# A change to a kernel

A Trainium2 kernel in raw Bass for eight cores. Each change is traced through the code before it is run; then its result is given, and at the end why.

## The inputs

From the reference program:

~~~python
kernel_name = 'mk_cond_seq_d4_seqx_r4_31fcd0'
~~~

The reference program's inputs, by name, type and shape, before any split over the cores:

~~~text
x: float32 [16, 256, 256]
cond_2048: float32 [16, 512]
mask_BxSx1_fk1: float32 [16, 256, 1]
mask_BxS_ff1: float32 [16, 256]
mask_BxS_ik0: int32 [16, 256]
L0_cond_ln_w: float32 [256]
L0_cond_ln_b: float32 [256]
L0_cond_Wq: float32 [256, 256]
L0_cond_bq: float32 [256]
L0_cond_Wk: float32 [256, 256]
L0_cond_bk: float32 [256]
L0_cond_Wv: float32 [256, 256]
L0_cond_bv: float32 [256]
L0_cond_W_emb: float32 [512, 512]
L0_cond_b_emb: float32 [512]
L0_cond_ln2_w: float32 [256]
L0_cond_ln2_b: float32 [256]
L0_cond_W_out: float32 [256, 256]
L0_cond_b_out: float32 [256]
L1_cond_norm_w: float32 [256]
L1_cond_norm_b: float32 [256]
L1_cond_q_w: float32 [256, 256]
L1_cond_q_b: float32 [256]
L1_cond_k_w: float32 [256, 256]
L1_cond_k_b: float32 [256]
L1_cond_v_w: float32 [256, 256]
L1_cond_v_b: float32 [256]
L1_cond_emb_w: float32 [512, 512]
L1_cond_emb_b: float32 [512]
L1_cond_sb_norm_w: float32 [256]
L1_cond_sb_norm_b: float32 [256]
L1_cond_out_w: float32 [256, 256]
L1_cond_out_b: float32 [256]
L2_cond_norm_scale: float32 [256]
L2_cond_norm_bias: float32 [256]
L2_cond_Wq: float32 [256, 256]
L2_cond_bq: float32 [256]
L2_cond_Wk: float32 [256, 256]
L2_cond_bk: float32 [256]
L2_cond_Wv: float32 [256, 256]
L2_cond_bv: float32 [256]
L2_cond_film_emb_W: float32 [512, 512]
L2_cond_film_emb_b: float32 [512]
L2_cond_film_norm_scale: float32 [256]
L2_cond_film_norm_bias: float32 [256]
L2_cond_film_out_W: float32 [256, 256]
L2_cond_film_out_b: float32 [256]
L3_cond_ln_g: float32 [256]
L3_cond_ln_b: float32 [256]
L3_cond_ada_w: float32 [768, 512]
L3_cond_ada_b: float32 [768]
L3_cond_in_proj_w: float32 [1024, 256]
L3_cond_conv_w: float32 [512, 4]
L3_cond_conv_b: float32 [512]
L3_cond_x_proj_w: float32 [96, 512]
L3_cond_dt_proj_w: float32 [512, 64]
L3_cond_dt_proj_b: float32 [512]
L3_cond_A_log: float32 [512, 16]
L3_cond_D_param: float32 [512]
L3_cond_out_proj_w: float32 [256, 512]
~~~

## The kernel

This version passes the check below. Parts that the changes do not touch are left out, as marked.

~~~python
from contextlib import ExitStack
import numpy as np
import concourse.bass as bass
from concourse import mybir
F32 = mybir.dt.float32
BF16 = mybir.dt.bfloat16
I32 = mybir.dt.int32
ALU = mybir.AluOpType
ACT = mybir.ActivationFunctionType
AX = mybir.AxisListType
P = 128
CORES = 8
B, T, D = 2, 256, 256
# ... lines 14 to 19 left out
LANES = range(B)
# ... lines 21 to 28 left out
SH = HEADS[1]
DH = D // SH
HG = 4
GROUPS_OF_HEADS = SH // HG
HEAD_ROWS = P // HG
MAX_ROW, MASK_ROW = DH, DH + 1
PADDED = GROUPS_OF_HEADS * P
VW = 32
VECTORS = tuple((f"{n}{l}", FT) for l in range(3) for n in ("ln_w", "ln_b")) \
    + (("bk0", FT), ("bk2", FT), ("bq1", GROUPS_OF_HEADS), ("bk1", GROUPS_OF_HEADS)) \
# ... lines 39 to 44 left out
    def __init__(self, sem, per=1):
        self.sem, self.per = sem, per
    def nth(self, step, n):
        return step * self.per + n
def wait(eng, signal, step, n=1):
    eng.wait_ge(signal.sem, signal.nth(step, n))
# ... lines 51 to 61 left out
class Persistent:
    def __init__(self, nc, ctx):
        def sb(name, shape, dt=F32):
            return ctx.enter_context(nc.sbuf_tensor(name, shape, dt))
# ... lines 66 to 85 left out
def attention_layers(nc, a, keep):
    used = []
    with ExitStack() as ctx:
        def sb(name, shape, dt=F32):
            return ctx.enter_context(nc.sbuf_tensor(name, shape, dt))
# ... lines 91 to 104 left out
        keep2_raw = sb("keep2_raw", [P, B * TT], I32)
        keep2 = sb("keep2", [P, B * TT])
        keep_row = [col["keep0"], col["keep1"], keep2[:]]
# ... lines 108 to 123 left out
        k_feats = lanes("k_feats", [P, FT, T])
        k_negmax = lanes("k_negmax", [P, FT])
        k_sum = lanes("k_sum", [P, FT])
        k_rows = lanes("k_rows", [P, TT, D])
        q_rows = lanes("q_rows", [P, TT, D])
        q_max = lanes("q_max", [P, TT * max(HEADS)])
        q_rsum = lanes("q_rsum", [P, TT * max(HEADS)])
        q_feats = lanes("q_feats", [P, FT, T])
        v_rows = lanes("v_rows", [P, TT, D])
        v_bias = lanes("v_bias", [P, TT, D])
        att = lanes("att", [P, FT, P])
        y = lanes("y", [P, TT, D])
        mask_pad = lanes("mask_pad", [P, T])
        k_pad = lanes("k_pad", [P, GROUPS_OF_HEADS, T])
        q_pad = lanes("q_pad", [P, GROUPS_OF_HEADS, T])
        negmax = lanes("negmax", [P, TT, GROUPS_OF_HEADS, P])
        flat = [t[:].rearrange(pattern) for t, pattern in
                ((emb_w[0], "p k n -> p (k n)"), (w[0], "p k m n -> p (k m n)"), (emb_w[1], "p k n -> p (k n)"))]
        warm = sb("warm", [P, TT])
        v_heads = lanes("v_heads", [P, TT, SH, VW])
        probs = [t[:, at:at + HG * T].rearrange("p (h s t) -> p h s t", h=HG // 2, s=TT)
                 for t, at in ((flat[0], HG * T), (flat[1], HG * T), (flat[2], 0), (flat[2], HG * T))]
        y_heads = [flat[p][:, 0:HG * T].rearrange("p (g t) -> p g t", t=T) for p in LANES]
        y_rsum = lanes("y_rsum", [P, TT * SH])
        bank_a = [ctx.enter_context(nc.psum_tensor(f"bank_a_{p}", [P, 1024], F32)) for p in LANES]
        bank_b = [ctx.enter_context(nc.psum_tensor(f"bank_b_{p}", [P, 1024], F32)) for p in LANES]
        banks = [bank_a, bank_b]
        def upper(bank):
            return bank[:, 512:1024]
        emb_bank = [upper(bank) for bank in (bank_b[1], bank_a[0], bank_b[1], bank_a[0])]
        emb_ps = [upper(bank)[:, 0:2 * FT * B].rearrange("p (m b) -> p m b", b=B)
# ... lines 155 to 166 stand in the diff
            return bank[:, 0:TT * D].rearrange("p (t f) -> p t f", t=TT)
        def by_group(bank):
            return bank[:].rearrange("p (g t) -> p g t", g=GROUPS_OF_HEADS)
        def by_pair(bank):
            return bank[:].rearrange("p (h s t) -> p h s t", h=HG // 2, s=TT)
        h_turn = [[by_feat(bank_a[1]), by_feat(upper(bank_a[1]))] if l == 1 else [by_feat(bank_a[p]) for p in LANES]
                  for l in range(3)]
        h_out = [[by_row(bank_b[0]), by_row(upper(bank_b[0]))] if l == 1 else [by_row(bank_b[p]) for p in LANES]
                 for l in range(3)]
        def by_head(rows_tile, heads):
            return rows_tile.rearrange("p t (h e) -> p (t h) e", h=heads)
        def x_lane(p):
            return x[:, p * TT:(p + 1) * TT, :]
        x_in = [sem(f"x_in{p}") for p in LANES]
        vec_in, cond_in, mask_in = sem("vec_in"), sem("cond_in"), [sem(f"mask_in{l}") for l in range(3)]
        w_in = [sem(f"w_in{l}") for l in range(3)]
        w0_in = [sem("w0_qk_in"), sem("w0_vo_in")]
        emb_in = [sem(f"emb_in{l}") for l in range(4)]
        gate_b_in = sem("gate_b_in")
        made, ident_made, filled, keep_made = sem("made"), sem("ident_made"), sem("filled"), sem("keep_made")
        eps_added = [sem(f"eps_added_{p}") for p in LANES]
        cond_ready, emb_rowed, emb_copied, emb_done, mod_step = (
            sem(n) for n in ("cond_ready", "emb_rowed", "emb_copied", "emb_done", "mod_step"))
        pad_made = signals("pad_made")
        gate_done, gate_ready, rate_step = (sem(n) for n in ("gate_done", "gate_ready", "rate_step"))
        N_FILLS = 3 * B
        x_stats, x_rstd, x_normed = signals("x_stats"), signals("x_rstd"), signals("x_normed")
        x_turned, feats_ready = signals("x_turned"), signals("feats_ready")
        v_done, v_read, v_ready = signals("v_done"), signals("v_read"), signals("v_ready")
        y_ready, y_stats, y_rstd, y_normed = signals("y_ready"), signals("y_stats"), signals("y_rstd"), signals("y_normed")
        h_turned, h_ready, out_done = signals("h_turned"), signals("h_ready"), signals("out_done")
# ... lines 198 to 208 left out
        key_done, key_ready, query_done, query_ready = (
            signals(n) for n in ("key_done", "key_ready", "query_done", "query_ready"))
        raw_done, max_ready = signals("raw_done"), signals("max_ready")
        max_turned, query_shifted = signals("max_turned"), signals("query_shifted")
        scores_done, exp_ready, pv_done = signals("scores_done"), signals("exp_ready"), signals("pv_done")
        yh_ready, yh_turned, y_inverted = signals("yh_ready"), signals("yh_turned"), signals("y_inverted")
# ... lines 215 to 231 left out
        MOD_STEPS = 5
# ... lines 233 to 252 left out
        def tensor_begin(pe, l):
            for p in LANES:
                wait(pe, x_normed[p], l)
                turn_rows(pe, by_feat(bank_a[p]), rows[p], x_turned[p])
# ... lines 257 to 262 left out
        def tensor_end(pe, l):
            for p in LANES:
                turn_normed_y(pe, l, p)
            if l == 0:
                stay_warm(pe, upper(bank_a[1]), ident, 4)
            for p in LANES:
                project_h(pe, l, p)
        def tensor_linear(pe, l):
            i, v_first = LINEAR_STEP[l], l == 2
            for p in LANES:
                wait(pe, feats_ready[p], l)
                project_feats(pe, bank_b[p], feats[p], w[l][:, :, K, :], k_done[p])
            for p in LANES:
                project_rows(pe, by_row(bank_a[p]), feats[p], w[l][:, :, Q, :], q_done[p])
            if l == 0:
                pe.wait_ge(w0_in[1], 16)
            else:
                pe.wait_ge(mod_step, 3 * MOD_STEPS)
            for p in LANES:
                project_rows(pe, by_row(upper(bank_a[p])), feats[p], w[l][:, :, V, :], v_done[p])
            if l == 0:
                embed_rows(pe, 0)
            for p in LANES:
                wait(pe, k_normed[p] if v_first else k_exp[p], 0 if v_first else i)
                for t in range(TT):
                    for f in range(FT):
                        last = pe.transpose(by_row(bank_b[p])[:, t, f * P:(f + 1) * P],
# ... lines 290 to 292 left out
            turn_rows(pe, by_feat(upper(bank_b[0])), q_rows[0], q_turned[0])
            att_w, att_x = (v_rows, k_rows) if v_first else (k_rows, v_rows)
            for p in LANES:
                wait(pe, v_ready[p], l)
                wait(pe, k_ready[p], i)
                for f in range(FT):
                    for t in range(TT):
                        last = pe.matmul(bank_a[p][:, f * P:(f + 1) * P], att_w[p][:, t, f * P:(f + 1) * P],
                                         att_x[p][:, t, f * P:(f + 1) * P], start=(t == 0), stop=(t == TT - 1))
                last.then_inc(att_done[p].sem, 1)
            wait(pe, q_exp[1], i)
            turn_rows(pe, by_feat(upper(bank_b[1])), q_rows[1], q_turned[1])
            for p in LANES:
                wait(pe, att_ready[p], i)
                wait(pe, q_ready[p], i)
                for t in range(TT):
                    for f in range(FT):
                        last = pe.matmul(by_row(bank_b[p])[:, t, f * P:(f + 1) * P], q_feats[p][:, f, t * P:(t + 1) * P],
                                         att[p][:, f, :], start=True, stop=True)
                last.then_inc(y_done[p].sem, 1)
            if l == 0:
                embed_columns(pe, 0)
            else:
                embed_rows(pe, 3)
                embed_columns(pe, 3)
                embed_gate(pe)
        PAIRS_OF_HEADS = SH // 2
        def project_padded(pe, p, target, n, done, halves):
            for g in range(2 * halves[0], 2 * halves[-1] + 2):
                for k in range(FT):
                    last = pe.matmul(by_group(target[p])[:, g, :], w_pad[:, k, 1 - n, g * P:(g + 1) * P], feats[p][:, k, :],
                                     start=(k == 0), stop=(k == FT - 1))
                if g % 2 == 1:
                    last.then_inc(done[p].sem, 1)
        def head_rows(tile, j, g):
            return tile[j * HEAD_ROWS:(j + 1) * HEAD_ROWS, g, :]
        def scores(pe, slots, left, right, g, done):
            for half in range(TT):
                for j in range(HG):
                    last = pe.matmul(by_pair(slots[j // 2])[:, j % 2, half, :],
# ... lines 333 to 347 stand in the diff
            if free > PAIRS_OF_HEADS:
                wait(pe, exp_ready[1], 0, free - PAIRS_OF_HEADS)
            elif free > 0:
                wait(pe, exp_ready[0], 0, free)
            scores(pe, [score_ring[(n + i) % len(score_ring)] for i in range(2)], k_pad[p], q_pad[p], g, scores_done[p])
        def turn_max(pe, p):
            wait(pe, max_ready[p], 0, PAIRS_OF_HEADS)
            for g in range(GROUPS_OF_HEADS):
                for half in range(TT):
                    last = pe.transpose(by_group(max_slot[p])[:, g, half * P:(half + 1) * P], negmax[p][:, half, g, :], ident[:])
            last.then_inc(max_turned[p].sem, 1)
        def weigh_values(pe, p, g):
            wait(pe, exp_ready[p], 0, 2 * g + 2)
            for half in range(TT):
                for j in range(HG):
                    last = pe.matmul(by_group(head_slot)[j * VW:(j + 1) * VW, g, :], v_heads[p][:, half, g * HG + j, :],
                                     probs[score_unit(p, 2 * g + j // 2) % len(probs)][:, j % 2, half, :],
                                     start=(half == 0), stop=(half == TT - 1))
            last.then_inc(pv_done[p].sem, 1)
        def turn_heads(pe, p):
            wait(pe, yh_ready[p], 0)
            for t in range(TT):
                for g in range(SH // HG):
                    last = pe.transpose(turn_slot[p][:, (t * 4 + g) * P:(t * 4 + g + 1) * P],
                                        y_heads[p][:, g, t * P:(t + 1) * P], ident[:])
            last.then_inc(yh_turned[p].sem, 1)
# ... lines 374 to 401 stand in the diff
            wait(pe, query_shifted[0], 0)
            wait(pe, max_ready[1], 0, PAIRS_OF_HEADS - 2)
            key_scores(pe, 0, 0)
            turn_max(pe, 1)
            for p in LANES:
                for g in range(GROUPS_OF_HEADS):
                    if g + 1 < GROUPS_OF_HEADS:
                        key_scores(pe, p, g + 1)
                    elif p == 0:
                        key_scores(pe, 1, 0)
                    if g == 0:
                        if p == 0:
                            wait(pe, query_shifted[1], 0)
                        else:
                            wait(pe, yh_ready[0], 0)
                    if p == 1 and g + 1 == GROUPS_OF_HEADS:
                        turn_heads(pe, 0)
                    weigh_values(pe, p, g)
            turn_heads(pe, 1)
            for p in LANES:
                turn_normed_y(pe, l, p)
                project_h(pe, l, p)
            embed_rows(pe, 2)
            embed_columns(pe, 2)
        def scalar_begin(act, l):
            for p in LANES:
                wait(act, x_turned[p], l)
                for f in range(FT):
                    last = act.activation(feats[p][:, f, :], by_feat(bank_a[p])[:, f, :], ACT.Identity,
                                          bias=col[f"ln_b{l}"][:, f:f + 1], scale=col[f"ln_w{l}"][:, f:f + 1])
                last.then_inc(feats_ready[p].sem, 1)
        def scalar_end(act, l):
            act.wait_ge(mod_step, MOD_STEPS * (l + 1))
# ... lines 435 to 440 left out
        def scalar_linear(act, l):
# ... lines 442 to 453 left out
            for p in LANES:
                wait(act, k_turned[p], i)
                act.activation(k_rows[p][:], by_row(bank_b[p]), ACT.Copy).then_inc(k_ready[p].sem, 1)
            wait(act, q_shifted[1], i)
            act.activation(q_rows[1][:], q_rows[1][:], ACT.Exp).then_inc(q_exp[1].sem, 1)
            for p in LANES:
                wait(act, q_turned[p], i)
                act.activation(q_feats[p][:], by_feat(upper(bank_b[p])), ACT.Copy).then_inc(q_ready[p].sem, 1)
            if l == 0:
                act.activation(keep.decay_rate[:], col["a_log"], ACT.Exp).then_inc(rate_step, 1)
            act.activation(warm[:], keep.eps[:], ACT.Silu)
        def copy_rows(act, l):
            act.wait_ge(emb_rowed, l + 1)
            last = act.activation(emb_rows[l][:, 0:2 * D], emb_bank[l], ACT.Copy)
            if l == 3:
                last = act.activation(emb_rows[l][:, 2 * D:3 * D], gate_bank[:, 0:D], ACT.Copy)
            last.then_inc(emb_copied, 1)
        def scalar_softmax(act):
            for p in LANES:
                for g in range(GROUPS_OF_HEADS):
                    wait(act, query_done[p], 0, g // 2 + 1)
                    act.activation(q_pad[p][:, g, :], by_group(query_slot[p])[:, g, :], ACT.Identity,
                                   bias=col["bq1"][:, g:g + 1]).then_inc(query_ready[p].sem, 1)
            act.activation(warm[:], keep.eps[:], ACT.Exp)
            for p in LANES:
                for u in range(PAIRS_OF_HEADS):
                    n = score_unit(p, u)
                    wait(act, scores_done[p], 0, u // 2 + 1)
                    if n >= PAIRS_OF_HEADS + len(probs):
                        wait(act, pv_done[1], 0, (u - len(probs)) // 2 + 1)
                    elif n >= len(probs):
# ... lines 485 to 490 stand in the diff
            n = MOD_STEPS * l
            dve.wait_ge(emb_done, l + 1)
            dve.tensor_tensor(emb[l][:], emb_ps[l], col[f"emb_b{l}"].unsqueeze(2).broadcast_to([P, 2 * FT, B]), ALU.add)\
               .then_inc(mod_step, 1)
            dve.wait_ge(mod_step, n + 1)
            dve.tensor_scalar(gain[l][:], emb[l][:, scale, :], 1.0, None, ALU.add).then_inc(mod_step, 1)
            dve.wait_ge(mod_step, n + 2)
            dve.tensor_tensor(keep.mod_scale[l][:], gain[l][:], col[f"mod_w{l}"].unsqueeze(2).broadcast_to([P, FT, B]),
                              ALU.mult).then_inc(mod_step, 1)
            dve.tensor_tensor(gain[l][:], gain[l][:], col[f"mod_b{l}"].unsqueeze(2).broadcast_to([P, FT, B]), ALU.mult)\
               .then_inc(mod_step, 1)
            dve.wait_ge(mod_step, n + 4)
            dve.tensor_tensor(keep.mod_shift[l][:], gain[l][:], emb[l][:, shift, :], ALU.add).then_inc(mod_step, 1)
        def row_stats(dve, p, source, done):
            for t in range(TT):
                dve.bn_stats(stats[p][:, t, :], source[:, t, :])
            dve.drain()
            for t in range(TT):
                last = dve.bn_aggr(mean_var[p][:, t, :], stats[p][:, t, :])
            last.then_inc(done.sem, 1)
        def row_norm(dve, p, l, source, rstd_done, done):
            wait(dve, rstd_done, l)
            for t in range(TT):
                last = dve.tensor_scalar(rows[p][:, t, :], source[:, t, :], mean_var[p][:, t, 0:1], rstd[p][:, t:t + 1],
                                         ALU.subtract, ALU.mult)
            last.then_inc(done.sem, 1)
        def gpsimd_bias(pool, l):
            for p in LANES:
                if l == 1 and p == 0:
                    wait(pool, key_ready[0], 0, 1)
                elif l == 2 and p == 0:
# ... lines 522 to 525 left out
                                   keep_row[l][:, p * TT:(p + 1) * TT].unsqueeze(2).broadcast_to([P, TT, D]), ALU.mult)\
                    .then_inc(bias_kept[p].sem, 1)
        def gpsimd_rstd(pool, l, after):
            for p in LANES:
                if after == "x":
                    row_rstd(pool, p, l, x_stats[p], x_rstd[p], 2 * l + 1)
                else:
                    row_rstd(pool, p, l, y_stats[p], y_rstd[p], 2 * l + 2)
        def row_rstd(pool, p, l, stats_done, done, nth):
            wait(pool, stats_done, l)
            pool.tensor_tensor(rstd[p][:], mean_var[p][:, :, 1], keep.eps[:], ALU.add).then_inc(eps_added[p], 1)
            pool.wait_ge(eps_added[p], nth)
            pool.tensor_tensor(rstd[p][:], rstd[p][:], keep.minus_half[:], ALU.pow).then_inc(done.sem, 1)
        def x_norms(dve, l):
            for p in LANES:
                row_norm(dve, p, l, x_lane(p), x_rstd[p], x_normed[p])
        def add_bias(dve, l):
            for p in LANES:
                dve.tensor_tensor(x_lane(p), x_lane(p), row[l]["b_out"].unsqueeze(1).broadcast_to([P, TT, D]), ALU.add)\
                   .then_inc(bias_added[p].sem, 1)
        def add_x(dve, l, p):
            wait(dve, out_done[p], l)
            wait(dve, bias_added[p], l)
            dve.tensor_tensor(x_lane(p), h_out[l][p], x_lane(p), ALU.add).then_inc(x_ready[p].sem, 1)
            if l < 2:
                wait(dve, x_ready[p], l)
                row_stats(dve, p, x_lane(p), x_stats[p])
        def vector_begin(dve):
            for p in LANES:
                dve.wait_ge(x_in[p], 16)
                row_stats(dve, p, x_lane(p), x_stats[p])
# ... lines 557 to 564 stand in the diff
                    row_norm(dve, p, l, y[p], y_rstd[p], y_normed[p])
            else:
                for p in LANES:
                    wait(dve, y_ready[p], l)
                    row_stats(dve, p, y[p], y_stats[p])
                for p in LANES:
                    row_norm(dve, p, l, y[p], y_rstd[p], y_normed[p])
                    if l == 0 and p == 0:
                        modulate(dve, 0)
            if l == 0:
                dve.wait_ge(rate_step, 1)
                dve.tensor_scalar(keep.decay_rate[:], keep.decay_rate[:], -1.0, None, ALU.mult).then_inc(rate_step, 1)
            if l == 2:
                modulate(dve, 3)
                dve.wait_ge(gate_done, 1)
                dve.wait_ge(gate_b_in, 16)
                dve.tensor_tensor(keep.gate[:], gate_ps, gate_b[:].unsqueeze(1).broadcast_to([P, B, D]), ALU.add)\
                   .then_inc(gate_ready, 1)
            if l != 1:
                add_bias(dve, l)
            add_x(dve, l, 0)
            add_x(dve, l, 1)
            if l < 2:
                x_norms(dve, l + 1)
        def vector_linear(dve, l):
            i, v_first, heads = LINEAR_STEP[l], l == 2, HEADS[l]
            dh = D // heads
# ... lines 592 to 597 stand in the diff
                    dve.tensor_scalar(mask_bias[p][:], key_mask[l][:, p, :], 1.0, 1e6, ALU.subtract, ALU.mult)\
                       .then_inc(mask_made[p].sem, 1)
                else:
                    dve.tensor_scalar(mask_bias[p][:], key_mask[l][:, p, :], 1.0, -1e30, ALU.is_equal, ALU.mult)\
                       .then_inc(mask_made[p].sem, 1)
            for p in LANES:
                wait(dve, k_done[p], i)
                wait(dve, mask_made[p], i)
                for f in range(FT):
                    last = dve.scalar_tensor_tensor(k_feats[p][:, f, :], by_feat(bank_b[p])[:, f, :],
                                                    col[f"bk{l}"][:, f:f + 1], mask_bias[p][:], ALU.add, ALU.add)
                last.then_inc(k_biased[p].sem, 1)
                wait(dve, k_biased[p], i)
                dve.tensor_reduce(k_negmax[p][:], k_feats[p][:], AX.X, ALU.max, negate=True).then_inc(k_masked[p].sem, 1)
            for p in LANES:
                wait(dve, q_done[p], i)
                dve.tensor_tensor(q_rows[p][:], by_row(bank_a[p]), row[l]["bq"].unsqueeze(1).broadcast_to([P, TT, D]),
                                  ALU.add).then_inc(q_read[p].sem, 1)
                wait(dve, q_read[p], i)
                dve.tensor_reduce(q_max[p][:, 0:n_q], by_head(q_rows[p][:], heads), AX.X, ALU.max)\
                   .then_inc(q_maxed[p].sem, 1)
                wait(dve, q_maxed[p], i)
                dve.tensor_tensor(by_head(q_rows[p][:], heads), by_head(q_rows[p][:], heads),
                                  q_max[p][:, 0:n_q].unsqueeze(2).broadcast_to([P, n_q, dh]), ALU.subtract)\
                   .then_inc(q_shifted[p].sem, 1)
                wait(dve, k_exp[p], i)
                dve.reciprocal(k_sum[p][:], k_sum[p][:]).then_inc(k_inverted[p].sem, 1)
                if v_first:
                    wait(dve, k_inverted[p], i)
                    for f in range(FT):
# ... lines 628 to 630 left out
            for p in LANES:
                wait(dve, v_done[p], l)
                wait(dve, bias_kept[p], l)
                for t in range(TT):
                    last = dve.scalar_tensor_tensor(v_rows[p][:, t, :], by_row(upper(bank_a[p]))[:, t, :],
# ... lines 636 to 638 left out
            for p in LANES:
                wait(dve, att_done[p], i)
                wait(dve, k_inverted[p], i)
                got = bank_a[p][:, 0:FT * P].rearrange("p (f e) -> p f e", e=P)
# ... lines 643 to 656 left out
            for p in LANES:
                wait(dve, y_done[p], i)
                wait(dve, q_inverted[p], i)
                dve.tensor_tensor(by_head(y[p][:], heads), by_head(by_row(bank_b[p]), heads),
                                  q_rsum[p][:, 0:n_q].unsqueeze(2).broadcast_to([P, n_q, dh]), ALU.mult)\
                   .then_inc(y_ready[p].sem, 1)
        def pad_key_mask(dve):
            dve.wait_ge(mask_in[1], 16 * B)
            for p in LANES:
                dve.tensor_scalar(mask_pad[p][:], mask_pad[p][:], 1.0, 1e6, ALU.subtract, ALU.mult).then_inc(pad_made[p].sem, 1)
        def vector_softmax(dve):
            l = 1
            def keys(p):
                wait(dve, pad_made[p], 0)
                for g in range(GROUPS_OF_HEADS):
                    wait(dve, key_done[p], 0, g // 2 + 1)
                    dve.scalar_tensor_tensor(k_pad[p][:, g, :], by_group(key_slot[p])[:, g, :], col["bk1"][:, g:g + 1],
                                             mask_pad[p][:], ALU.add, ALU.add).then_inc(key_ready[p].sem, 1)
            def maxima(p, g):
                wait(dve, raw_done[p], 0, g + 1)
                spots = negmax[p][:, :, g, :].rearrange("p s (j c) -> p j s c", c=HEAD_ROWS)[:, :, :, MAX_ROW]
                for i in range(2):
                    dve.tensor_reduce(spots[:, 2 * i:2 * i + 2, :], by_pair(raw_slot(p, 2 * g + i)), AX.X, ALU.max, negate=True)\
                       .then_inc(max_ready[p].sem, 1)
            def values(p):
                wait(dve, v_done[p], l)
                wait(dve, bias_kept[p], l)
                for t in range(TT):
                    last = dve.scalar_tensor_tensor(v_heads[p][:, t, :, 0:DH], by_row(value_slot[p])[:, t, :].rearrange("p (h e) -> p h e", e=DH),
                                                    keep_row[l][:, p * TT + t:p * TT + t + 1],
                                                    v_bias[p][:, t, :].rearrange("p (h e) -> p h e", e=DH), ALU.mult, ALU.add)
                last.then_inc(v_ready[p].sem, 1)
# ... lines 689 to 712 stand in the diff
            dve.reciprocal(y_rsum[p][:], got[:, :, DH:DH + 1].rearrange("p n e -> p (n e)")).then_inc(y_inverted[p].sem, 1)
            wait(dve, y_inverted[p], 0)
            dve.tensor_tensor(by_head(y[p][:], SH), got[:, :, 0:DH], y_rsum[p][:].unsqueeze(2)
                              .broadcast_to([P, TT * SH, DH]), ALU.mult).then_inc(y_ready[p].sem, 1)
        with nc.Block() as block:
            @block.sync
            def _(sp):
                for p in LANES:
                    sp.dma_start(x_lane(p), a["x"][p].rearrange("(t p) d -> p t d", p=P)).then_inc(x_in[p], 16)
                for first in (Q, V):
                    sp.dma_start(w[0][:, :, first:first + 2, :],
                                 a["w"][0][:, first:first + 2, :].rearrange("(k p) m n -> p k m n", p=P)).then_inc(w0_in[first // 2], 16)
                    if first == Q:
                        sp.dma_start(key_mask[0][:], a["mask"][0].partition_broadcast(P)).then_inc(mask_in[0], 16)
                        sp.dma_start(row_store[0][:], a["rows"][0].partition_broadcast(P)).then_inc(w_in[0], 16)
                sp.dma_start(emb_w[0][:], k_tiles(a["emb_w"][0])).then_inc(emb_in[0], 16)
                sp.dma_start(w_pad[:], a["w1_padded"].rearrange("(k p) m n -> p k m n", p=P)).then_inc(w_in[1], 16)
                sp.dma_start(w_vo[:], a["w1_vo"].rearrange("(k p) m n -> p k m n", p=P)).then_inc(w_in[1], 16)
                sp.dma_start(row_store[1][:], a["rows"][1].partition_broadcast(P)).then_inc(w_in[1], 16)
                for p in LANES:
                    sp.dma_start(mask_pad[p][:], a["mask"][1][p]).then_inc(mask_in[1], 16)
                for l in (1, 2, 3):
                    sp.dma_start(emb_w[l][:], k_tiles(a["emb_w"][l])).then_inc(emb_in[l], 16)
                sp.dma_start(gate_b[:], a["gate_b"].partition_broadcast(P)).then_inc(gate_b_in, 16)
                sp.dma_start(keep.out_w[:], k_tiles(a["out_w"])).then_inc(keep.mamba_w_in, 16)
                sp.dma_start(keep.in_w[:], k_tiles(a["in_w"])).then_inc(keep.mamba_w_in, 16)
                sp.dma_start(keep.x_w[:], k_tiles(a["x_w"])).then_inc(keep.mamba_w_in, 16)
                sp.dma_start(keep.dt_w[:], a["dt_w"]).then_inc(keep.mamba_w_in, 16)
                sp.dma_start(w[2][:], a["w"][2].rearrange("(k p) m n -> p k m n", p=P)).then_inc(w_in[2], 16)
                sp.dma_start(row_store[2][:], a["rows"][2].partition_broadcast(P)).then_inc(w_in[2], 16)
                sp.dma_start(key_mask[2][:], a["mask"][2].partition_broadcast(P)).then_inc(mask_in[2], 16)
                sp.dma_start(keep2_raw[:], a["keep2"]).then_inc(mask_in[2], 16)
            @block.gpsimd
            def _(pool):
# ... lines 747 to 752 left out
                pool.affine_select(out=ident[:], in_=ident[:], compare_op=ALU.not_equal, fill=1.0, base=0,
# ... lines 754 to 759 left out
                for j in range(KE):
                    make(pool.affine_select(out=pick[:], in_=pick[:], compare_op=ALU.not_equal, fill=1.0,
                                            base=-j * HEAD_ROWS, pattern=[[-1, B]], channel_multiplier=1))
                make(pool.tensor_copy(pick_wide[:], pick[:].unsqueeze(2).broadcast_to([P, B, P])))
                gpsimd_rstd(pool, 0, "x")
                for l in (0, 2):
                    dh = D // HEADS[l]
                    make(pool.memset(block_mask[l][:], 1.0))
                    view = block_mask[l][:].rearrange("p (h e) -> p h e", e=dh)
                    make(pool.affine_select(out=view, in_=view, compare_op=ALU.is_ge, fill=0.0, base=0,
                                            pattern=[[-dh, P // dh], [0, dh]], channel_multiplier=1))
                    make(pool.affine_select(out=view, in_=view, compare_op=ALU.is_ge, fill=0.0, base=dh - 1,
                                            pattern=[[dh, P // dh], [0, dh]], channel_multiplier=-1))
                pool.wait_ge(vec_in, 16)
                pool.wait_ge(w_in[0], 16)
                gpsimd_bias(pool, 0)
                wait(pool, bias_kept[B - 1], 0)
                for p in LANES:
                    for part, value in ((negmax[p][:], 0.0), (v_heads[p][:, :, :, DH + 1:VW], 0.0),
                                        (v_heads[p][:, :, :, DH:DH + 1], 1.0)):
                        pool.memset(part, value).then_inc(filled, 1)
                gpsimd_rstd(pool, 0, "y")
                gpsimd_rstd(pool, 1, "x")
                pool.wait_ge(w_in[1], 16 * 3)
                gpsimd_bias(pool, 1)
                for mask, width in ((keep.row_mask4, QUARTER), (keep.row_mask2, 2 * QUARTER)):
                    make(pool.memset(mask[:], 0.0))
                    for first in range(0, P, width):
                        make(pool.affine_select(out=mask[:], in_=mask[:], compare_op=ALU.not_equal, fill=1.0,
                                                base=-first, pattern=[[-1, width]], channel_multiplier=1))
                pool.wait_ge(vec_in, 16)
                pool.wait_ge(ident_made, 1)
# ... lines 792 to 800 stand in the diff
            def _(pe):
                pe.wait_ge(ident_made, 1)
                stay_warm(pe, upper(bank_b[0]), ident, 12)
                tensor_begin(pe, 0)
                pe.wait_ge(w0_in[0], 16)
                tensor_linear(pe, 0)
                tensor_end(pe, 0)
                pe.wait_ge(mod_step, MOD_STEPS)
                embed_rows(pe, 1)
                stay_warm(pe, bank_a[1], ident, 8)
                embed_columns(pe, 1)
                tensor_begin(pe, 1)
                pe.wait_ge(w_in[1], 16 * 3)
                tensor_softmax(pe)
                tensor_begin(pe, 2)
                pe.wait_ge(w_in[2], 16 * 2)
                tensor_linear(pe, 2)
                tensor_end(pe, 2)
            @block.scalar
            def _(act):
                act.dma_start(cond[:], k_tiles(a["cond_t"])).then_inc(cond_in, 16)
                act.dma_start(keep.vectors[:], a["vectors"]).then_inc(vec_in, 16)
                act.wait_ge(cond_in, 16)
                act.wait_ge(filled, KE)
                act.activation(cond_wide[:, :, 0:B], cond[:], ACT.Silu).then_inc(cond_ready, 1)
                act.wait_ge(vec_in, 16)
                scalar_begin(act, 0)
                scalar_linear(act, 0)
                scalar_end(act, 0)
                copy_rows(act, 1)
                scalar_begin(act, 1)
                scalar_softmax(act)
                scalar_end(act, 1)
                copy_rows(act, 2)
                scalar_begin(act, 2)
                scalar_linear(act, 2)
                copy_rows(act, 3)
                scalar_end(act, 2)
            @block.vector
            def _(dve):
                vector_begin(dve)
                dve.wait_ge(vec_in, 16)
                dve.wait_ge(w_in[0], 16)
                dve.wait_ge(made, 15)
# ... lines 845 to 853 stand in the diff
                dve.wait_ge(w_in[2], 16 * 2)
                vector_linear(dve, 2)
                vector_end(dve, 2)
                for p in LANES:
                    wait(dve, x_ready[p], 2)
    nc.all_engine_barrier()
    nc.clear_and_free_semaphores(used)
    nc.all_engine_barrier()
GROUPS = ((0, 4), (4, 2), (6, 4), (10, 2), (12, 4))
FOURS, TWOS = (0, 2, 4), (1, 3)
PAIRS = N // 2
LAG = 2
TAIL = 4
def mamba(nc, a, keep, out):
    l = 3
    ND, NH, NS = 4, 3, 3
    WHOLE_PAIRS = MT * PAIRS - TAIL // 2
    WHOLE = MT * N - TAIL
    with ExitStack() as ctx:
        def sb(name, shape, dt=F32):
            return ctx.enter_context(nc.sbuf_tensor(name, shape, dt))
        def ps(name, shape):
            return ctx.enter_context(nc.psum_tensor(name, shape, F32))
        def sem(name):
            return ctx.enter_context(nc.semaphore(name))
        col, ident, x = keep.col, keep.ident, keep.x
        stats = [sb(f"m_stats_{p}", [P, TT, 6]) for p in LANES]
        mean_var = [sb(f"m_mean_var_{p}", [P, TT, 2]) for p in LANES]
        rstd = [sb(f"m_rstd_{p}", [P, TT]) for p in LANES]
        rows = [sb(f"m_rows_{p}", [P, TT, D]) for p in LANES]
        feats = sb("m_feats", [P, FT, BT])
# ... lines 885 to 964 left out
        with nc.Block() as block:
# ... lines 966 to 1168 left out
            def _(act):
# ... lines 1170 to 1182 left out
                def copy_dtu(m):
                    act.wait_ge(dtu_turned, m + 1)
                    act.activation(dtu_t[m % 2][:].rearrange("p k d -> p (k d)"), front[:], ACT.Copy).then_inc(dtu_t_ready, 1)
                def copy_y(m):
                    act.wait_ge(y_added, min(PAIRS * (m + 1), WHOLE_PAIRS))
                    act.activation(y_rows[:], y_bank[:], ACT.Copy).then_inc(y_copied, 1)
# ... lines 1189 to 1211 left out
                act.activation(dt_rows[:], dbl_bank[0:RANK, :], ACT.Copy).then_inc(dbl_ready, 1)
                act.wait_ge(b_turned, 1)
                act.activation(b_t[:], b_bank, ACT.Copy).then_inc(b_ready, 1)
# ... lines 1215 to 1338 left out
def kernel(**inputs):
# ... lines 1340 to 1361 left out
    def padded(v):
        spread = np.zeros(v.shape[:-1] + (GROUPS_OF_HEADS, HG, HEAD_ROWS), v.dtype)
        spread[..., 0:DH] = v.reshape(v.shape[:-1] + (GROUPS_OF_HEADS, HG, DH))
        return spread.reshape(v.shape[:-1] + (PADDED,))
    pad_bias = {n: padded(layer[1][n]).reshape(GROUPS_OF_HEADS, HG, HEAD_ROWS) for n in ("bq", "bk")}
# ... lines 1367 to 1384 left out
    a = {
# ... lines 1386 to 1397 left out
        "keep2": tensor("keep2", split("mask_BxS_ik0", columns)),
# ... lines 1399 to 1406 left out
~~~

## The check

Each version is built for the chip and then run in the instruction-level simulator with its race detector on. The run must end, and the outputs must be finite and agree with the reference within bounds. A version can fail by a data race, a semaphore race, a deadlock, NaN or inf, wrong values, a read of memory that it has not written, or a refusal by the build. The simulator fills memory that was never written with NaN and refuses most reads of bytes that still belong to an earlier tile.

## Change 1, to the kernel above

~~~diff
--- before.py
+++ after.py
@@ -155,12 +155,12 @@
                   for bank in (bank_b[1], bank_b[1], bank_a[0], bank_b[1])]
         gate_bank = upper(bank_a[1])
         gate_ps = upper(bank_b[0]).rearrange("p (b d) -> p b d", b=B)
-        key_slot, query_slot = [bank_a[p] for p in LANES], [bank_b[p] for p in LANES]
-        value_slot = [bank_a[1], upper(bank_a[1])]
-        raw_ring = [(bank_a[0], bank_b[0]), (bank_a[1], bank_b[1], bank_a[0])]
-        score_ring = (bank_b[0], bank_a[0], bank_a[1])
-        max_slot = [bank_b[0], bank_b[1]]
-        head_slot, turn_slot = bank_b[1], [bank_a[0], bank_b[1]]
+        key_slot, query_slot = [bank_a[0], bank_b[0]], [bank_b[0], bank_b[0]]
+        value_slot = [bank_b[0], upper(bank_b[0])]
+        raw_ring = (bank_a[1], bank_b[1], bank_a[0])
+        score_ring = (bank_b[0], bank_b[1], bank_a[1])
+        max_slot = [bank_b[0], bank_a[0]]
+        head_slot, turn_slot = bank_a[0], [bank_b[1], bank_a[0]]
         def by_feat(bank):
             return bank[:, 0:FT * T].rearrange("p (f t) -> p f t", f=FT)
         def by_row(bank):
@@ -333,15 +333,17 @@
                                      head_rows(left, j, g)[:, half * P:(half + 1) * P], head_rows(right, j, g),
                                      start=True, stop=True)
             last.then_inc(done.sem, 1)
-        def raw_slot(p, u):
-            return raw_ring[p][u % len(raw_ring[p])]
-        def raw_scores(pe, p, g):
-            free = 2 * g + 2 - len(raw_ring[p])
-            if free > 0:
-                wait(pe, max_ready[p], 0, free)
-            scores(pe, [raw_slot(p, 2 * g + i) for i in range(2)], q_pad[p], k_pad[p], g, raw_done[p])
         def score_unit(p, u):
             return p * PAIRS_OF_HEADS + u
+        def raw_slot(p, u):
+            return raw_ring[score_unit(p, u) % len(raw_ring)]
+        def raw_scores(pe, p, g):
+            free = score_unit(p, 2 * g) + 2 - len(raw_ring)
+            if free > PAIRS_OF_HEADS:
+                wait(pe, max_ready[1], 0, free - PAIRS_OF_HEADS)
+            elif free > 0:
+                wait(pe, max_ready[0], 0, free)
+            scores(pe, [raw_slot(p, 2 * g + i) for i in range(2)], q_pad[p], k_pad[p], g, raw_done[p])
         def key_scores(pe, p, g):
             n = score_unit(p, 2 * g)
             free = n + 2 - len(score_ring)
@@ -374,28 +376,29 @@
         def tensor_softmax(pe):
             l = 1
             wait(pe, feats_ready[0], l)
-            project_padded(pe, 0, key_slot, 0, key_done, (0, 1))
-            project_padded(pe, 0, query_slot, 1, query_done, (0, 1))
+            project_padded(pe, 0, key_slot, 0, key_done, (0,))
+            project_padded(pe, 0, query_slot, 1, query_done, (0,))
+            project_padded(pe, 0, key_slot, 0, key_done, (1,))
             wait(pe, feats_ready[1], l)
-            project_padded(pe, 1, key_slot, 0, key_done, (0,))
+            pe.wait_ge(mod_step, 2 * MOD_STEPS)
+            wait(pe, key_ready[0], 0, 2)
+            wait(pe, query_ready[0], 0, 2)
+            raw_scores(pe, 0, 0)
+            project_padded(pe, 0, query_slot, 1, query_done, (1,))
             wait(pe, key_ready[0], 0, GROUPS_OF_HEADS)
+            raw_scores(pe, 0, 1)
             wait(pe, query_ready[0], 0, GROUPS_OF_HEADS)
-            raw_scores(pe, 0, 0)
-            project_padded(pe, 1, key_slot, 0, key_done, (1,))
-            pe.wait_ge(mod_step, 2 * MOD_STEPS)
-            project_padded(pe, 1, query_slot, 1, query_done, (0,))
-            raw_scores(pe, 0, 1)
-            project_padded(pe, 1, query_slot, 1, query_done, (1,))
+            project_padded(pe, 1, key_slot, 0, key_done, (0, 1))
             raw_scores(pe, 0, 2)
             wait(pe, key_ready[1], 0, GROUPS_OF_HEADS)
+            project_padded(pe, 1, query_slot, 1, query_done, (0, 1))
+            raw_scores(pe, 0, 3)
+            wait(pe, query_ready[1], 0, GROUPS_OF_HEADS)
             for p in LANES:
                 project_rows(pe, by_row(value_slot[p]), feats[p], w_vo[:, :, 0, :], v_done[p])
-                if p == 0:
-                    raw_scores(pe, 0, 3)
-            wait(pe, query_ready[1], 0, GROUPS_OF_HEADS)
+            raw_scores(pe, 1, 0)
             for p in LANES:
                 wait(pe, v_ready[p], l)
-            raw_scores(pe, 1, 0)
             turn_max(pe, 0)
             for g in range(1, GROUPS_OF_HEADS):
                 raw_scores(pe, 1, g)
@@ -485,6 +488,8 @@
                         wait(act, pv_done[0], 0, (n - len(probs)) // 2 + 1)
                     act.activation(probs[n % len(probs)], by_pair(score_ring[n % len(score_ring)]), ACT.Exp)\
                        .then_inc(exp_ready[p].sem, 1)
+            wait(act, pv_done[1], 0, GROUPS_OF_HEADS)
+            act.activation(y_heads[1], by_group(head_slot), ACT.Copy).then_inc(yh_ready[1].sem, 1)
             act.activation(warm[:], keep.eps[:], ACT.Silu)
         def modulate(dve, l):
             shift, scale = (slice(0, FT), slice(FT, 2 * FT)) if l == 3 else (slice(FT, 2 * FT), slice(0, FT))
@@ -557,8 +562,8 @@
             x_norms(dve, 0)
         def vector_end(dve, l):
             if l == 1:
+                copy_heads(dve)
                 for p in LANES:
-                    copy_heads(dve, p)
                     divide_heads(dve, p)
                     wait(dve, y_ready[p], l)
                     row_stats(dve, p, y[p], y_stats[p])
@@ -592,6 +597,8 @@
             n_q = TT * heads
             if l == 2:
                 modulate(dve, 2)
+                dve.wait_ge(mask_in[2], 16 * 2)
+                dve.tensor_scalar(keep2[:], keep2_raw[:], 1.0, None, ALU.not_equal).then_inc(keep_made, 1)
             dve.wait_ge(mask_in[l], 16)
             for p in LANES:
                 if l == 0:
@@ -689,24 +696,23 @@
             def shift_query(p):
                 wait(dve, max_turned[p], 0)
                 dve.tensor_tensor(q_pad[p][:], by_group(max_slot[p]), q_pad[p][:], ALU.add).then_inc(query_shifted[p].sem, 1)
-            modulate(dve, 1)
-            add_bias(dve, l)
             keys(0)
             maxima(0, 0)
+            maxima(0, 1)
             keys(1)
-            maxima(0, 1)
             maxima(0, 2)
+            maxima(0, 3)
             values(0)
-            maxima(0, 3)
             values(1)
             maxima(1, 0)
             shift_query(0)
             for g in range(1, GROUPS_OF_HEADS):
                 maxima(1, g)
             shift_query(1)
-        def copy_heads(dve, p):
-            wait(dve, pv_done[p], 0, GROUPS_OF_HEADS)
-            dve.tensor_copy(y_heads[p], by_group(head_slot)).then_inc(yh_ready[p].sem, 1)
+            add_bias(dve, l)
+        def copy_heads(dve):
+            wait(dve, pv_done[0], 0, GROUPS_OF_HEADS)
+            dve.tensor_copy(y_heads[0], by_group(head_slot)).then_inc(yh_ready[0].sem, 1)
         def divide_heads(dve, p):
             wait(dve, yh_turned[p], 0)
             got = turn_slot[p][:].rearrange("p (n e) -> p n e", e=VW)
@@ -792,9 +798,9 @@
                 make(pool.tensor_tensor(keep.skip[:], ident[:].unsqueeze(1).broadcast_to([P, MT, P]),
                                         col["d"].unsqueeze(2).broadcast_to([P, MT, P]), ALU.mult))
                 gpsimd_rstd(pool, 1, "y")
+                gpsimd_rstd(pool, 2, "x")
                 pool.wait_ge(keep_made, 1)
                 pool.wait_ge(w_in[2], 16 * 2)
-                gpsimd_rstd(pool, 2, "x")
                 gpsimd_bias(pool, 2)
                 gpsimd_rstd(pool, 2, "y")
             @block.tensor
@@ -845,9 +851,8 @@
                 vector_linear(dve, 0)
                 vector_end(dve, 0)
                 pad_key_mask(dve)
+                modulate(dve, 1)
                 dve.wait_ge(w_in[1], 16 * 3)
-                dve.wait_ge(mask_in[2], 16 * 2)
-                dve.tensor_scalar(keep2[:], keep2_raw[:], 1.0, None, ALU.not_equal).then_inc(keep_made, 1)
                 dve.wait_ge(filled, KE + N_FILLS)
                 vector_softmax(dve)
                 vector_end(dve, 1)
~~~

### Trace

1. The hunks in order.
- Banks: `key_slot` becomes a0,b0; `query_slot` b0,b0; `value_slot` b0 lower/upper; one `raw_ring` (a1,b1,a0); `score_ring` (b0,b1,a1); `max_slot` b0,a0; `head_slot` a0; `turn_slot` b1,a0.
- `raw_slot`/`raw_scores`: ring indexed by `score_unit`, with waits on `max_ready[0]` or `[1]`.
- `tensor_softmax`: new PE order.
- `scalar_softmax`: ACT copies a0 into `y_heads[1]` and increments `yh_ready[1]`.
- `vector_end`/`copy_heads`: DVE copies only lane 0, before the loop.
- `vector_linear(2)`: makes `keep2`, increments `keep_made`.
- `vector_softmax`: new order, `add_bias` last, `modulate(1)` taken out.
- Pool: `gpsimd_rstd(2,"x")` before the `keep_made` wait.
- DVE block: `modulate(1)` after `pad_key_mask`; the `keep2` lines leave.

2. Sizes. `by_group` splits 1024 columns with t=T=256, so GROUPS_OF_HEADS is 4, SH 16, PAIRS_OF_HEADS 8. Each named tensor spans two 2 KiB banks: groups 0,1 lower and 2,3 upper.

3. First projections. After `feats_ready[0]`, PE writes K groups 0,1 to a0 lower, Q groups 0,1 to b0 lower, K groups 2,3 to a0 upper. a0 lower was read by `scalar_begin(1)`, closed by `feats_ready[0]`. b0 lower was `h_out[0][0]`, read in `add_x(0,0)`, ahead of the `x_normed` that feeds `feats_ready`. a0 upper was `emb_bank[1]`, read by ACT's `copy_rows(1)`; ACT runs that before `scalar_begin(1)`, and the Trainium skill gives ScalarE a strict FIFO. DVE reads a0 lower while PE writes a0 upper: different banks, so no collision.

4. `raw_scores(0,0)`: units 0,1, free = -1, slots a1,b1. Could b1 upper still hold `emb_ps[1]` unread? `pe.wait_ge(mod_step, 2 * MOD_STEPS)` needs all ten steps, including the `emb_ps[1]` read. a1 is covered by `feats_ready[1]`. Operands of group 0 are covered by `key_ready[0]>=2` and `query_ready[0]>=2`. The four row tiles j go to four separate banks (`slots[j // 2]`, `j % 2`).

5. Can that `mod_step` wait hang? DVE runs `modulate(1)` before `vector_softmax`; it needs `emb_done>=2`, from `embed_columns(pe, 1)`, which PE issues before `tensor_begin(1)`. The rows copy is on ACT after `scalar_end(0)`, whose `mod_step` wait needs only 5. No cycle.

6. Lane 0 continues. Q half 1 goes to b0 upper. Then `key_ready[0]>=4`, and `raw_scores(0,1)`: units 2,3, free 1, slots a0,a1. a0 is freed by key_ready 4; a1 (unit 0) by `max_ready[0]>=1`. After `query_ready[0]>=4`, K lane 1 overwrites b0, both halves having been read by ACT.
`raw_scores(0,2)`: units 4,5, free 3, slots b1 (unit 1) and a0 (unit 2): three maxima suffice. DVE runs keys(0), maxima(0,0), (0,1), keys(1), so the third maximum does not depend on keys(1), and keys(1) needs only a projection already issued.

7. `key_ready[1]>=4` frees b0 for Q lane 1. `raw_scores(0,3)`: units 6,7, free 5, slots a1 (unit 3), b1 (unit 4). The fifth maximum is from maxima(0,2), after keys(1). `query_ready[1]>=4` then frees b0 for both value projections, in separate banks.

8. `raw_scores(1,0)`: units 8,9, free 7, so `max_ready[0]>=7`; slots a0 (unit 5), a1 (unit 6). maxima(0,3) runs on DVE before values(0) and its `raw_done[0]` 4 is already issued. `turn_max(0)` writes b0 after both `v_ready`, so the values were read, and after `max_ready[0]>=8`. The values need `bias_kept` from Pool, whose visible lane-0 wait is `key_ready[0]>=1`, long met.

9. Lane switch: units 10,11 go to b1,a0 with free 9, waiting only `max_ready[1]>=1`. Is unit 7 in b1 read? That needs `max_ready[0]>=8`, which `turn_max(0)` took earlier on PE. Unit 8 in a0 is lane 1's first maximum. Units 12,13 use a1 (unit 9), b1 (unit 10) behind 3; units 14,15 use a0 (unit 11), a1 (unit 12) behind 5. All agree. DVE's `shift_query(0)` sits after maxima(1,0), and PE issues `turn_max(0)` after `raw_scores(1,0)`: no cycle.

10. Key scores. Units 0,1 use b0,b1. b0 is freed by `query_shifted[0]`; b1 last held unit 13, the sixth lane-1 maximum, matched by `PAIRS_OF_HEADS - 2`. `turn_max(1)` writes a0 after `max_ready[1]>=8`, covering unit 14; the same wait covers unit 15 in a1 before key_scores(0,1) writes a1. `weigh_values(0,0)` writes a0 after `query_shifted[1]`.

11. Lane 1 heads. PE waits `yh_ready[0]` before overwriting a0; DVE's `copy_heads` waits `pv_done[0]>=4` and signals it. `turn_heads(0)` into b1 occurs at p=1,g=3 before the last weigh. Is unit 13 (u=5) consumed? `weigh_values(1,2)` waited `exp_ready[1]>=6`, so yes. Units 14,15 are in a1,b0.

12. New ACT copy: it waits `pv_done[1]>=4`, reads a0 in PSUM fp32, writes SBUF `flat[1][:, 0:1024]`. The adjacent probs[1] starts at 1024, so no overlap. Could ACT waiting there block PE? `weigh_values(1,3)` needs `exp_ready[1]>=8`, issued before the copy. `turn_heads(1)` then writes a0 after `yh_ready[1]`. Shapes match, [P,4,256] each side.

13. End of the layer. `turn_normed_y` uses a1 halves and `project_h` b0 halves, units 14,15 having been exponentiated under `exp_ready[1]>=8`. `embed_rows(2)` uses b1 upper: `divide_heads(0)` read it before the normalized y that PE turns. `embed_columns(2)` uses a0 upper: `divide_heads(1)` likewise. `tensor_linear(2)` writes V to upper(a) only after `mod_step` 15.

14. `add_bias` at the end of `vector_softmax`: `add_x` waits `bias_added`, and DVE's earlier x reads are closed by its `key_done` waits, which follow from `x_normed`. `w_in[1]>=48` still precedes it.

15. `keep_made` moved into `vector_linear(2)`. DVE reaches that after `x_norms(2)`, which needs Pool's `x_rstd` step 2. Pool now does `gpsimd_rstd(pool, 2, "x")` before `pool.wait_ge(keep_made, 1)`, so the possible deadlock closes. `eps_added` order 4,5,6 is kept. `mask_in[2]>=32` covers both DMAs; the later `>=16` is already satisfied. DVE's use of `keep2` follows `bias_kept`, which Pool gives after `keep_made`. Pool's l==2 wait in `gpsimd_bias` is left out.

16. Weighing: no fault found. The riskiest access is unit 10 overwriting b1 when the ring passes between lanes; the `max_ready[0]>=8` wait in `turn_max(0)` closes it. Some residual risk lies in omitted helper lines. The forecast is a pass.

Verdict before the run: it passes the check (chance of passing: 90 in 100).

### Result

The version passed the check.

## Why change 1 passed

A near version deadlocked:

~~~text
DeadlockException: Deadlock detected!
simulate(): machine quiescent with 5 timeline(s) still parked — deadlock:
  Core 0: DVE waits for PL, PL waits for DVE.
  Core 0: DVE is stuck at I-1255 (EventSemaphore, just before kernel.py:519): x_rstd_0 (Sem137) is 2 and must be >= 3. PL I-203 (TensorTensor, kernel.py:543) would add 1, but comes 5 instructions after I-198, where PL is stuck.
  Core 0: PL is stuck at I-198 (EventSemaphore, just before kernel.py:541): keep_made (Sem122) is 0 and must be >= 1. DVE I-1272 (TensorScalarPtr, kernel.py:601) would add 1, but comes 17 instructions after I-1255, where DVE is stuck.
[cut]
~~~

From that version to this one:

~~~diff
--- before.py
+++ after.py
@@ -799,7 +799,7 @@
                                         col["d"].unsqueeze(2).broadcast_to([P, MT, P]), ALU.mult))
                 gpsimd_rstd(pool, 1, "y")
+                gpsimd_rstd(pool, 2, "x")
                 pool.wait_ge(keep_made, 1)
                 pool.wait_ge(w_in[2], 16 * 2)
-                gpsimd_rstd(pool, 2, "x")
                 gpsimd_bias(pool, 2)
                 gpsimd_rstd(pool, 2, "y")
~~~

The weak point is the new place of the `keep2` conversion. DVE now increments `keep_made` inside `vector_linear(dve, 2)`, which runs after `vector_end(dve, 1)`. That function ends with `x_norms(dve, l + 1)`, so DVE first waits in `row_norm` for `x_rstd[p]` at layer 2, a count of 3. Pool produces that count in `gpsimd_rstd(pool, 2, "x")`.

In the passing version that call stands before `pool.wait_ge(keep_made, 1)`. Pool needs only `x_stats` for it, which `add_x` signals through `row_stats` before `x_norms`. DVE then gets its count, leaves layer 1, and raises `keep_made`.

The near version has the call below the wait. Its message shows the cycle: DVE I-1255 holds at `x_rstd_0` 2 of 3, the increment I-203 lies after Pool's stop at I-198 on `keep_made`, and the DVE increment I-1272 lies after I-1255. Moving the one Pool line is the whole difference.

The rule comes from the code and the message: each queue stops at its wait, so an increment behind that wait cannot release it. Before change 1 the Pool order was the same, but DVE raised `keep_made` before `vector_softmax(dve)`, ahead of the layer-2 `x_norms`, and this protected it.

The trace in hindsight. The forecast was right. Step 15 decided it: it followed DVE from `vector_linear(2)` back to `x_norms(2)` and closed the cycle with Pool's moved `gpsimd_rstd(pool, 2, "x")`, the line the near version's deadlock turns on. Step 16 named a different place, the ring at unit 10, as riskiest; its closing wait, `max_ready[0]>=8` in `turn_max(0)`, recounts correctly. Steps 8 and 15 rested in part on left-out lines of `gpsimd_bias`, and step 13 on left-out helpers such as `project_h` and `embed_rows`. The pass settles those doubts for the simulator only; a run on a chip was not run.

To carry over. When an increment moves later on one engine, list every wait that engine now passes first, and check that whatever the engine waiting for the increment gives toward those signals, directly or through another engine, it issues before its own wait.
